# A change to a kernel

A Trainium2 kernel in raw Bass. Each change is traced through the code before it is run; then its result is given, and at the end why.

## The inputs

From the reference program:

~~~python
kernel_name = 'mk_xattn_ffn_d1_seqx_r8_776fa1'
_drawn_inputs = setup_inputs
def setup_inputs(seed: int=0):
    np.random.seed(seed)
    _w = jnp.asarray
    def _rec_inputs():
        import jax
        import jax.numpy as jnp
        _rk = jax.random.key(seed)
        x = 7.22e-05 + 1 * jax.random.normal(jax.random.fold_in(_rk, 1), (16, 128, 256), jnp.float32)
        _lenS = 128 - jax.random.randint(jax.random.fold_in(_rk, 7), (16,), 0, max(1, 128 // 4) + 1, jnp.int32)
        _lenS2 = 128 - jax.random.randint(jax.random.fold_in(_rk, 8), (16,), 0, max(1, 128 // 4) + 1, jnp.int32)
        _ctx_512P = jax.random.normal(jax.random.fold_in(_rk, 11), (16, 16, 64), jnp.float32)
        _ctx_512c = jax.random.dirichlet(jax.random.fold_in(_rk, 511), 0.3 * jnp.ones((16,), jnp.float32), (16, 128))
        _ctx_512t = jnp.einsum('bsk,bkd->bsd', _ctx_512c, _ctx_512P)
        _ctx_512t = _ctx_512t * jax.lax.rsqrt(jnp.mean(jnp.square(_ctx_512t)) + 1e-12) * 0.953939
        ctx_512 = -0.000514642 + 1.00011 * (_ctx_512t + 0.3 * jax.random.normal(jax.random.fold_in(_rk, 611), (16, 128, 64), jnp.float32))
        return (x, ctx_512)
    x, ctx_512 = _rec_inputs()
    def _L0_xattn_setup():
        import jax, jax.numpy as jnp
        import numpy as np
        import math
        NUM_Q_HEADS = 32
        NUM_KV_HEADS = 8
        key = jax.random.key(seed)
        k1, k2, k3 = jax.random.split(key, 3)
        B, S, E = (2, 256, 256)
        kv_E = NUM_KV_HEADS * (E // NUM_Q_HEADS)
        q = jax.random.normal(k1, (B, S, E), dtype=jnp.float32)
        k = jax.random.normal(k2, (B, S, kv_E), dtype=jnp.float32)
        v = jax.random.normal(k3, (B, S, kv_E), dtype=jnp.float32)
        return {'q': q, 'k': k, 'v': v}
    _L0_xattn_all = _L0_xattn_setup()
    _L0_xattn_in = {k: v for k, v in _L0_xattn_all.items() if k in ()}
    del _L0_xattn_all
    def _L0_ffn_setup():
        import jax, jax.numpy as jnp
        import numpy as np
        NUM_ACT = 2
        key = jax.random.key(seed)
        k1, k2, k3, k4, k5 = jax.random.split(key, 5)
        B, S, D, I, E = (4, 64, 256, 512, 8)
        x = jax.random.normal(k1, (B, S, D), dtype=jnp.float32)
        gate_w = jax.random.normal(k2, (E, D), dtype=jnp.float32) * 0.02
        w1 = jax.random.normal(k3, (E, I, D), dtype=jnp.float32) * 0.02
        w2 = jax.random.normal(k4, (E, D, I), dtype=jnp.float32) * 0.02
        w3 = jax.random.normal(k5, (E, I, D), dtype=jnp.float32) * 0.02
        return {'x': x, 'gate_w': gate_w, 'w1': w1, 'w2': w2, 'w3': w3}
    _L0_ffn_all = _L0_ffn_setup()
    _L0_ffn_in = {k: v for k, v in _L0_ffn_all.items() if k in ('gate_w', 'w1', 'w2', 'w3')}
    del _L0_ffn_all
    return {'x': x, 'ctx_512': ctx_512, 'L0_ffn_gate_w': _L0_ffn_in['gate_w'], 'L0_ffn_w1': _L0_ffn_in['w1'], 'L0_ffn_w2': _L0_ffn_in['w2'], 'L0_ffn_w3': _L0_ffn_in['w3']}
def setup_inputs(seed=0):
    import zlib
    import numpy as np
    out = dict(_drawn_inputs(seed))
    spreads = {}
    factors = {'L0_ffn_gate_w': 5.254, 'L0_ffn_w1': 4.615, 'L0_ffn_w2': 4.568, 'L0_ffn_w3': 4.567}
    for name, (base, spread) in spreads.items():
        noise = np.random.default_rng([zlib.crc32(name.encode()), seed]).standard_normal(out[name].shape)
        drawn = base * np.exp(spread * noise) if base else spread * noise
        out[name] = jnp.asarray(drawn.astype(out[name].dtype))
    for name, factor in factors.items():
        out[name] = (out[name] * factor).astype(out[name].dtype)
    return out
~~~

## The kernel

This version passes the check below. Parts that the changes do not touch are left out, as marked.

~~~python
from contextlib import ExitStack
import concourse.bass as bass
from concourse import mybir
from concourse.bass import IndirectOffsetOnAxis
ALU = mybir.AluOpType
ACT = mybir.ActivationFunctionType
AX = mybir.AxisListType
F32 = mybir.dt.float32
BF16 = mybir.dt.bfloat16
F32R = mybir.dt.float32r
I32 = mybir.dt.int32
U32 = mybir.dt.uint32
P = 128
B, D, KV, G, HD = 16, 256, 8, 4, 8
H = KV * G
T = B * P
E, F, TOPK = 8, 512, 2
KC, FC = D // P, F // P
EPS = 1e-5
SCALE = 1.0 / float(HD) ** 0.5
TERMS = [(0, 0), (1, 0), (2, 0), (0, 1), (1, 1), (0, 2)]
RUNS = [(0, 3), (24, 2), (40, 1)]
K_RUNS = [(0, 3), (3, 2), (5, 1)]
QK_ROWS = len(TERMS) * HD
NEG_ROW = P - 3
QUAD = 4
STRIP = P // QUAD
ROUNDS = KV // QUAD
HALF = STRIP // ROUNDS
KV_AT = [2 * (k % QUAD) + k // QUAD for k in range(KV)]
XR, KR, VR, QR = 8, 4, 3, 4
GROUPS = [(0, 1), (1, 4), (4, 8), (8, 12), (12, 16)]
UNITS = [(b, b + 2) for b in range(0, B - 2, 2)] + [(B - 2, B - 1), (B - 1, B)]
LAST = len(UNITS) - 1
def rows_gone(p):
    return sum(16 * TOPK * (hi - lo) for lo, hi in UNITS[p % 2:p + 1:2])
PAIR_OF_ONES = 1 + 0x3F80 / 2 ** 23
FILL = (1, 0, 1, 1, 1, 0, 1, 1)
REGION = T + P
RW = D + 2
SPLIT, EARLY = 512, 5
NT = (TOPK * T + E * (P - 1)) // P
RING = 4
C_ID, C_TRI, C_ONE, C_IOTA, C_BASE, C_TILE, C_END = 0, 128, 256, 384, 392, 400, 400 + NT
def constants():
    import numpy as np
    c = np.zeros((P, C_END), np.float32)
    p = np.arange(P)
    c[:, C_ID:C_ID + P] = np.eye(P)
    c[:, C_TRI:C_TRI + P] = p[:, None] < p[None, :]
    c[:, C_ONE:C_ONE + P] = 1.0
    c[:, C_IOTA:C_IOTA + E] = np.arange(E)
    c[:, C_BASE:C_BASE + E] = np.arange(E) * REGION
    c[:, C_TILE:C_TILE + NT] = np.arange(NT) * P
    i = (np.arange(B + 1)[None, :] * P + p[:, None]).astype(np.int32)
    return c, i
def build(nc, x, kT, v, gateT, w1T, w3T, w2T, cf, ci, out):
    kparts_d = nc.dram_tensor("kparts_d", (3, B * HD, KV * P), BF16, kind="Internal").ap()
    qparts_d = nc.dram_tensor("qparts_d", (B, KC, 3, P, P), BF16, kind="Internal").ap()
    slots_d = nc.dram_tensor("slots_d", (E * REGION + P, RW), F32, kind="Internal").ap()
    with ExitStack() as ctx:
        attention = ExitStack()
        def sb(name, shape, dt=F32):
            return ctx.enter_context(nc.sbuf_tensor(name, shape, dt))
        def sb1(name, shape, dt=F32):
            return attention.enter_context(nc.sbuf_tensor(name, shape, dt))
        def sem(name):
            return ctx.enter_context(nc.semaphore(name))
        def sems(name, n):
            return [sem(f"{name}{i}") for i in range(n)]
        w2 = sb("w2", [P, E * FC * D])
        gate = sb("gate", [P, KC, E])
        cst = sb("cst", [P, C_END])
        tok_id = sb("tok_id", [P, B + 1], I32)
        ident = cst[:, C_ID:C_ID + P]
        identb = sb("identb", [P, P], BF16)
        trib = sb("trib", [P, P], BF16)
        onesb = sb("onesb", [P, P], BF16)
        pad = sb("pad", [P, RW])
        cnti = sb("cnti", [P, 2, E], I32)
        ntl = sb("ntl", [P, E])
        cum = sb("cum", [P, E])
        ge = sb("ge", [P, NT, E])
        gn = sb("gn", [P, NT, E])
        te = sb("te", [P, NT])
        nx = sb("nx", [P, E])
        ta = sb("ta", [P, NT])
        row0 = sb("row0", [P, NT], I32)
        texp = sb("texp", [P, NT], I32)
        dst = sb("dst", [P, E], I32)
        w13 = sb1("w13", [P, 2, E * KC * F])
        early = sb1("early", [P, EARLY * SPLIT])
        qst_raw = sb1("qst", [P, QR * H * P // 2])
        prob = sb1("prob", [P, KV, G * P])
        qst = qst_raw[:, :].bitcast(BF16).rearrange("p (r h s) -> p r h s", r=QR, h=H)
        staging = prob[:, :, :].rearrange("p k n -> p (k n)")
# ... lines 97 to 146 left out
        bank = [ctx.enter_context(nc.psum_tensor(f"bank{i}", [P, 512], F32)) for i in range(8)]
# ... lines 148 to 181 left out
        R_LG, R_TOP, R_DLT, R_IDX, R_IDF, R_HOT = 1, 3, 4, 6, 7, 8
        ROOT0, ROOT = 11, 3
        W_PIECES = 8
        N_SPLIT = 2 * E * KC * F // SPLIT
        def split_column(m):
            return m // (N_SPLIT // 2), (m % (N_SPLIT // 2)) * SPLIT
        FIRST = RING + 1
        ROLLED = (NT - FIRST - 1) // RING
# ... lines 190 to 197 left out
        def known_below(j, n):
            return isinstance(j, int) and j < n
        def ring_count(j, r):
            return (j - r) * (16 // RING)
# ... lines 202 to 206 left out
        def held_x(b):
            return xin[:, b, :] if b < XR else xin2[:, b - XR, :]
# ... lines 209 to 211 left out
            def load_x(b):
                sp.dma_start(held_x(b), x[b * P:(b + 1) * P, :]).then_inc(in_x[b], 16)
# ... lines 214 to 220 left out
            def store_k(j):
                sp.wait_ge(k_split, (1, 3, 4)[j])
                sp.dma_start(kparts_d[j], kp[:, j, :]).then_inc(kparts_out, 16)
# ... lines 224 to 410 left out
        def _(pool):
# ... lines 412 to 440 left out
            def add_res(b):
                pool.wait_ge(y_step, 2 * b + 2)
                if b >= XR:
                    pool.wait_ge(in_res[b % 2], 16 * ((b - XR) // 2 + 1))
                if b >= 2:
                    pool.wait_ge(x2_out[b % 2], 16 * (b // 2))
                    pool.wait_ge(norm2, b - 1)
                pool.tensor_tensor(x2[:, b % 2, :], att[:, :], xin[:, b, :] if b < XR else xres[:, b % 2, :], ALU.add).then_inc(x2_ready, 1)
            def put_tokens(p):
                lo, hi = UNITS[p]
                if 2 <= p < LAST:
                    pool.wait_ge(rows_out[p % 2], rows_gone(p - 2))
                held = rows[:, lo % 4:lo % 4 + hi - lo, :, D:D + 1].rearrange("p u k o -> p u (k o)")
                pool.tensor_copy(held.bitcast(I32), tok_id[:, lo:hi, None].broadcast_to((P, hi - lo, TOPK)))\
                    .then_inc(tok_put, 1)
            def add_seen(p):
                pool.wait_ge(route, ROUTE * (p + 1))
                if p >= 1:
                    pool.wait_ge(rank_ready, p)
                lo, hi = UNITS[p]
                for b in range(lo, hi):
                    pool.wait_ge(seen_ready, b + 1)
                    pool.tensor_tensor(seen[:, (p + 1) % 2, :], seen[:, (p + (b > lo)) % 2, :], hotb[:, b - lo, :],
                                       ALU.add).then_inc(seen_ready, 1)
            def scatter(p, u):
                lo, hi = UNITS[p]
                if u == 0:
                    pool.wait_ge(pos_step, POS * (p + 1))
                    pool.wait_ge(row_copied[p % 3], 16 * (p // 3 + 1))
                    pool.wait_ge(w_step, 3 * (p + 1))
                    pool.wait_ge(tok_put, p + 1)
                for k in range(TOPK):
                    n = TOPK * u + k
                    pool.indirect_dma_start(
                        slots_d, IndirectOffsetOnAxis(ap=slot[:, p % 3, n:n + 1], axis=0),
                        rows[:, lo % 4 + u, k, :], None).then_inc(rows_out[p % 2], 16)
# ... lines 477 to 484 left out
            def root_rows(n):
                if n == 2:
                    pool.memset(mhalf[:, :], -0.5).then_inc(half, 1)
                    pool.wait_ge(half, 1)
                pool.wait_ge(guess1, n + 3)
                root(rs1, mv1, *GROUPS[n], n - 2, root1)
            def root_unit(p):
                pool.wait_ge(eps2, p + 1)
                root(rs2, mv2, *UNITS[p], p, root2)
# ... lines 494 to 499 left out
            def split_lo(n):
                w, c = split_column(n)
                pool.wait_ge(hi_done, n + 1)
                pool.tensor_tensor(wlo[:, w, c:c + SPLIT], w13[:, w, c:c + SPLIT],
                                   whi[:, w, c:c + SPLIT], ALU.subtract).then_inc(lo_pool, 1)
            clear_q(0, 0)
            clear_q(1, 0)
            q_residual2(0)
            clear_q(2, 1)
            q_residual2(1)
            clear_q(3, 2)
            q_residual2(2)
            root_rows(2)
            clear_small()
            for i in range(-2, B):
                if i % 2 == 1 and 0 <= i + 1 < B:
                    neg_split(i + 1, 3)
                if i % 2 == 0 and 0 <= i + 1 < B:
                    neg_split(i + 1, 3)
                if i == 4:
                    split_lo(1)
                if i % 2 == 1 and 0 <= i - 3 < B - 2:
                    root_unit((i - 3) // 2)
                if i % 2 == 1 and 0 <= i - 5 < B - 2:
                    scatter((i - 5) // 2, 0)
                if i == 6:
                    root_rows(4)
                if i == 6:
                    split_lo(2)
                if i % 2 == 1 and 0 <= i - 1 < B:
                    add_res(i - 1)
                if i % 2 == 1 and 0 <= i - 5 < B - 2:
                    scatter((i - 5) // 2, 1)
                if i % 2 == 0 and 0 <= i - 1 < B:
                    add_res(i - 1)
                if i % 2 == 0 and 3 <= i + 5 < B:
                    q_residual2(i + 5)
                if i % 2 == 0 and 0 <= i - 4 < B - 2:
                    add_seen((i - 4) // 2)
                if i % 2 == 1 and 0 <= i + 2 < B:
                    neg_split(i + 2, 0)
                if i == 7:
                    split_lo(4)
                if i % 2 == 0 and 0 <= i + 2 < B:
                    neg_split(i + 2, 0)
                if i % 2 == 0 and 0 <= i + 2 < B:
                    neg_split(i + 2, 1)
                if i % 2 == 1 and 0 <= i + 2 < B:
                    neg_split(i + 2, 1)
                if i % 2 == 1 and 3 <= i + 5 < B:
                    q_residual2(i + 5)
                if i % 2 == 0 and 0 <= i + 2 < B:
                    neg_split(i + 2, 2)
                if i % 2 == 1 and 0 <= i + 2 < B:
                    neg_split(i + 2, 2)
                if i % 2 == 1 and 0 <= i - 3 < B - 2:
                    put_tokens((i - 3) // 2)
                if i == 1:
                    root_rows(3)
            root_unit(7)
            add_res(15)
            root_unit(8)
            add_seen(6)
            put_tokens(7)
            scatter(6, 0)
            scatter(6, 1)
            put_tokens(8)
            add_seen(7)
            scatter(7, 0)
            scatter(8, 0)
            pool.wait_ge(pads_out, 16 * (E + 2))
            for u in range(2):
                pool.wait_ge(x2_out[u], 16 * B // 2)
            def add_out(j, r4):
                pool.wait_ge(y2_read, j + 1)
                pool.wait_ge(meta_done, j + 1)
                pool.indirect_dma_start(
                    out, IndirectOffsetOnAxis(ap=meta[:, r4, 0:1].bitcast(I32), axis=0),
                    ys[:, r4, :], None, compute_op=ALU.add).then_inc(added[r4], 16)
            for j in range(NT):
                if j >= 1:
                    pool.wait_ge(added[(j - 1) % RING], ring_count(j - 1, (j - 1) % RING) + 16)
                add_out(j, j % RING)
        @block.tensor
        def _(pe):
            pe.wait_ge(in_id, 16)
            def q_transpose(b, turned, negated, ranked):
                pe.wait_ge(norm1, b + 1)
                if turned >= 0:
                    pe.wait_ge(q_res, turned + 1)
                if negated >= 0:
                    pe.wait_ge(negT_read, negated + 1)
                if ranked >= 0:
                    pe.wait_ge(pos_step, POS * ranked + 1)
                for c in range(KC):
                    m = pe.transpose(ps_a[:, c * P:(c + 1) * P], xn1[:, b % 2, c * P:(c + 1) * P], ident)
                m.then_inc(qT_ready, 1)
            def score_group(n):
                b, g = n // KV, n % KV
                if g == 0:
                    pe.wait_ge(qst_in[b % QR], 16 * len(RUNS) * (b // QR + 1))
                    pe.wait_ge(kst_in[b % KR], 16 * (len(K_RUNS) * (b // KR + 1) + (3 if b % KR == 0 else 0)))
                if n >= 3:
                    pe.wait_ge(max_done, n - 2)
                for _ in range(FILL[g]):
                    pe.matmul(ps_s[n % 3][:, :], qst[0:NEG_ROW, b % QR, G * g, :], kst[0:NEG_ROW, b % KR, 0:G * P],
                              start=True, stop=True)
                for h in range(G * g, G * g + G):
                    m = pe.matmul(ps_s[n % 3][:, (h % G) * P:(h % G + 1) * P], qst[0:NEG_ROW, b % QR, h, :],
                                  kst[0:NEG_ROW, b % KR, g * P:(g + 1) * P], start=True, stop=True)
                m.then_inc(s_ready, 1)
            def neg_transpose(b, turned, negated, ranked):
                pe.wait_ge(neg_step, 4 * b + 4)
                if b == 0:
                    pe.wait_ge(cast_b, 2)
                if turned >= 0:
                    pe.wait_ge(q_res, turned + 1)
                if negated >= 0:
                    pe.wait_ge(negT_read, negated + 1)
                if ranked >= 0:
                    pe.wait_ge(pos_step, POS * ranked + 1)
                pe.transpose(ps_a[0:3 * H, 0:P // 2].bitcast(BF16), negp[:, b % 2].rearrange("p j h -> p (j h)"),
                             identb[:, :]).then_inc(negT_ready, 1)
            def e_products(b, k):
                if k == 0:
                    pe.wait_ge(neg_in[b % QR], 16 * (b // QR + 1))
# ... lines 626 to 628 left out
                pe.matmul(ps_e[k % 2][:, :], kst[:, b % KR, kv * P:(kv + 1) * P],
                          qst[:, b % QR, kv * G:(kv + 1) * G, :].rearrange("p h s -> p (h s)"),
                          start=True, stop=True).then_inc(e_ready, 1)
            def pv(b, r):
                if r == 0:
                    pe.wait_ge(in_v[b % VR], 16 * (b // VR + 1))
                    if b >= 1:
                        pe.wait_ge(oT_read, b)
                pe.wait_ge(exp_done, KV * b + (r + 1) * QUAD)
                for j in range(QUAD):
                    k = r * QUAD + j
                    m = pe.matmul(ps_o[j * STRIP:(j + 1) * STRIP, :], vblk[:, b % VR, k, :], prob[:, k, :],
                                  start=(r == 0), stop=(r == ROUNDS - 1))
                m.then_inc(pv_done, 1)
            def y_transpose(b, shown, copied, routed):
                pe.wait_ge(oT_read, b + 1)
                if shown >= 0:
                    pe.wait_ge(y_step, 2 * shown + 2)
                if copied >= 0:
                    pe.wait_ge(xT2_read, copied + 1)
                if routed >= 0:
                    pe.wait_ge(route, ROUTE * routed + R_LG)
                for g in range(G):
                    m = pe.transpose(ps_b[:, g * P:(g + 1) * P], oT[:, g * P:(g + 1) * P], ident)
                m.then_inc(y_ready, 1)
            def x2_transpose(p, shown, copied, routed):
                lo, hi = UNITS[p]
                pe.wait_ge(norm2, hi)
                if shown >= 0:
                    pe.wait_ge(y_step, 2 * shown + 2)
                if copied >= 0:
                    pe.wait_ge(xT2_read, copied + 1)
                if routed >= 0:
                    pe.wait_ge(route, ROUTE * routed + R_LG)
                for b in range(lo, hi):
                    for c in range(KC):
                        m = pe.transpose(ps_b[:, ((b - lo) * KC + c) * P:((b - lo) * KC + c + 1) * P],
                                         rows[:, b % 4, 0, c * P:(c + 1) * P], ident)
                m.then_inc(xT2_ready, 1)
            def logits(p, shown):
                pe.wait_ge(xT2_read, p + 1)
                if p == 0:
                    pe.wait_ge(in_small, 32)
                if shown >= 0:
                    pe.wait_ge(y_step, 2 * shown + 2)
                lo, hi = UNITS[p]
                for u in range(hi - lo):
                    for c in range(KC):
                        m = pe.matmul(ps_b[:, u * E:(u + 1) * E], xn2T[:, u, c, :], gate[:, c, :],
                                      start=(c == 0), stop=(c == KC - 1))
                m.then_inc(lg_ready, 1)
            def ranks(p, turned, negated, ranked):
                lo, hi = UNITS[p]
                pe.wait_ge(route, ROUTE * (p + 1))
                pe.wait_ge(seen_ready, lo + 1)
                if p == 0:
                    pe.wait_ge(const_b, 2)
                if turned >= 0:
                    pe.wait_ge(q_res, turned + 1)
                if negated >= 0:
                    pe.wait_ge(negT_read, negated + 1)
                if ranked >= 0:
                    pe.wait_ge(pos_step, POS * ranked + 1)
                for u in range(hi - lo):
                    held = ps_a[:, u * E:(u + 1) * E]
                    pe.matmul(held, trib[:, :], hotb[:, u, :], start=True, stop=False)
                    if u == 1:
                        pe.matmul(held, onesb[:, :], hotb[:, 0, :], start=False, stop=False)
                    m = pe.matmul(held, onesb[:, :], seen[:, p % 2, :], start=False, stop=True)
                m.then_inc(rank_ready, 1)
# ... lines 699 to 702 left out
            for i in range(-2, B):
                if i >= 0:
                    e_products(i, 0)
                if 8 * i + 17 < KV * B:
                    score_group(8 * i + 17)
                if i >= 0:
                    e_products(i, 1)
                if i % 2 == 1 and 0 <= i - 5 < B - 2:
                    ranks((i - 5) // 2, max(2, min(i + 4, B - 1)), min(i, B - 1), (i - 7) // 2)
                if i % 2 == 0 and 0 <= i - 4 < B - 2:
                    logits((i - 4) // 2, min(i - 2, B - 1))
                if i % 2 == 1 and 0 <= i - 1 < B:
                    pv(i - 1, 1)
                if 8 * i + 18 < KV * B:
                    score_group(8 * i + 18)
                if i >= 0:
                    e_products(i, 2)
                if i % 2 == 0 and 0 <= i - 1 < B:
                    pv(i - 1, 1)
                if 8 * i + 19 < KV * B:
                    score_group(8 * i + 19)
                if i >= 0:
                    e_products(i, 3)
                if i % 2 == 0 and 0 <= i + 1 < B:
                    neg_transpose(i + 1, max(2, min(i + 4, B - 1)), min(i, B - 1), (i - 6) // 2)
                if i % 2 == 1 and 0 <= i + 1 < B:
                    neg_transpose(i + 1, max(2, min(i + 4, B - 1)), min(i, B - 1), (i - 5) // 2)
                if 8 * i + 20 < KV * B:
                    score_group(8 * i + 20)
                if i >= 0:
                    e_products(i, 4)
                if i % 2 == 0 and 0 <= i - 1 < B:
                    y_transpose(i - 1, min(i - 2, B - 1), (i - 4) // 2, (i - 4) // 2)
                if i % 2 == 1 and 0 <= i - 1 < B:
                    y_transpose(i - 1, min(i - 2, B - 1), (i - 5) // 2, (i - 5) // 2)
                if 8 * i + 21 < KV * B:
                    score_group(8 * i + 21)
                if i % 2 == 0 and 3 <= i + 5 < B:
                    q_transpose(i + 5, max(2, min(i + 4, B - 1)), min(i + 1, B - 1), (i - 6) // 2)
                if i >= 0:
                    e_products(i, 5)
                if i % 2 == 1 and 3 <= i + 5 < B:
                    q_transpose(i + 5, max(2, min(i + 4, B - 1)), min(i + 1, B - 1), (i - 5) // 2)
                if 8 * i + 22 < KV * B:
                    score_group(8 * i + 22)
                if i >= 0:
                    e_products(i, 6)
                if 8 * i + 23 < KV * B:
                    score_group(8 * i + 23)
                if i % 2 == 1 and 0 <= i < B:
                    pv(i, 0)
                if i % 2 == 0 and 0 <= i < B:
                    pv(i, 0)
                if i >= 0:
                    e_products(i, 7)
                if 8 * i + 24 < KV * B:
                    score_group(8 * i + 24)
                if i % 2 == 1 and 0 <= i - 3 < B - 2:
                    x2_transpose((i - 3) // 2, min(i - 1, B - 1), (i - 5) // 2, (i - 5) // 2)
            logits(6, 14)
            pv(15, 1)
            y_transpose(15, 14, 6, 6)
            x2_transpose(7, 15, 6, 6)
            logits(7, 15)
            ranks(6, 15, 15, 5)
            x2_transpose(8, 15, 7, 7)
            logits(8, 15)
            ranks(7, 15, 15, 6)
            ranks(8, 15, 15, 7)
            for n, held in enumerate((seen[:, LAST % 2, :], hotb[:, 0, :])):
                m = pe.matmul(ps_b[:, 0:E], onesb[:, :], held, start=(n == 0), stop=(n == 1))
            m.then_inc(cnt_ready, 1)
            pe.wait_ge(table, TABLE)
            pe.wait_ge(in_w2, 16 * W_PIECES)
            def tile_transpose(j, r4):
                pe.wait_ge(xs_in[r4], ring_count(j, r4) + 16)
                if not known_below(j, 1):
                    pe.wait_ge(xhi_done, j)
                    pe.wait_ge(xlo_done, j)
                for c in range(KC):
                    m = pe.transpose(ps_x[:, c * P:(c + 1) * P], xs[:, r4, c * P:(c + 1) * P], ident)
                m.then_inc(xT_ready, 1)
            def tile_h(j, u, w, e, bank_, done, used):
                pe.wait_ge(xhi_done, j + 1)
                if not known_below(j, 2):
                    pe.wait_ge(used, j - 1)
                for x_, w_ in ((xhi, whi), (xhi, wlo), (xlo, whi)):
                    if w_ is wlo and known_below(j, 1):
                        pe.wait_ge(lo_pool, 3)
                        pe.wait_ge(lo_late, (w + 1) * (N_SPLIT // 2) - 3)
                    if x_ is xlo:
                        pe.wait_ge(xlo_done, j + 1)
                    for c in range(KC):
                        m = pe.matmul(bank_[u][:, :], x_[:, u, c * P:(c + 1) * P],
                                      w_[:, w, bass.ds(e * (KC * F) + c * F, F)],
                                      start=(w_ is whi and x_ is xhi and c == 0), stop=(x_ is xlo and c == KC - 1))
                m.then_inc(done, 1)
            def g_transpose(j, u):
                pe.wait_ge(g_done, j + 1)
                if not known_below(j, 1):
                    pe.wait_ge(gT_read, j)
                for c in range(FC):
                    m = pe.transpose(ps_g[:, c * P:(c + 1) * P], gat[:, u, c * P:(c + 1) * P], ident)
                m.then_inc(gT_ready, 1)
            def tile_y(j, u, e):
                pe.wait_ge(gT_read, j + 1)
                if not known_below(j, 1):
                    pe.wait_ge(y2_read, j)
                for c in range(FC):
                    m = pe.matmul(ps_y[:, 0:D], gT[:, c, :], w2[:, bass.ds(e * (FC * D) + c * D, D)],
                                  start=(c == 0), stop=(c == FC - 1))
                m.then_inc(y2_ready, 1)
            def expert(j):
                return pe.value_load(texp[0:1, bass.ds(j, 1)], min_val=0, max_val=E - 1)
            def tile(j, u, r4):
                e = expert(j)
                tile_h(j, u, 0, e, ps_h1, h1_ready, sil_done)
                if not known_below(j, 1):
                    g_transpose(j - 1, 1 - u)
                tile_h(j, u, 1, e, ps_h3, h3_ready, g_done)
                if not (isinstance(j, int) and j == NT - 1):
                    tile_transpose(j + 1, (r4 + 1) % RING)
                if not known_below(j, 1):
                    tile_y(j - 1, 1 - u, expert(j - 1))
            tile_transpose(0, 0)
            tile_loop(pe, tile)
# ... lines 829 to 831 left out
        def _(act):
# ... lines 833 to 836 left out
            def load_x(b):
                act.dma_start(held_x(b), x[b * P:(b + 1) * P, :]).then_inc(in_x[b], 16)
# ... lines 839 to 859 left out
            def q_part2(b):
                act.wait_ge(q_res, b + 1)
                act.activation(qp[:, b % 2, :, 1, :], qres[:, :, :], ACT.Copy).then_inc(q_part, 1)
            def copy_oT(b):
                act.wait_ge(pv_done, ROUNDS * (b + 1))
                if b >= 1:
                    act.wait_ge(y_ready, b)
                act.activation(oT[:, :], ps_o[:, :], ACT.Copy).then_inc(oT_read, 1)
            def copy_x2T(p):
                n = (UNITS[p][1] - UNITS[p][0]) * D
                act.wait_ge(xT2_ready, p + 1)
                if p >= 1:
                    act.wait_ge(lg_ready, p)
                act.activation(xn2T[:, :, :, :].rearrange("p u c s -> p (u c s)")[:, 0:n], ps_b[:, 0:n], ACT.Copy)\
                    .then_inc(xT2_read, 1)
# ... lines 875 to 880 left out
            def split_hi(n):
                w, c = split_column(n)
                piece, r = n // 2, (n - EARLY) // 4
                act.wait_ge(in_w13[piece % 2], 16 * (piece // 2 + 1))
                if r >= QR:
                    act.wait_ge(pv_done, ROUNDS * B)
                elif r >= 0:
                    act.wait_ge(e_ready, 8 * (max(b for b in range(B) if b % QR == r) + 1))
                act.activation(whi[:, w, c:c + SPLIT], w13[:, w, c:c + SPLIT], ACT.Copy).then_inc(hi_done, 1)
            def normal1(b):
# ... lines 891 to 897 left out
                act.activation(xn1[:, b % 2, :].rearrange("p (c d h) -> p c h d", c=KC, d=HD),
                               held_x(b).rearrange("p (c h d) -> p c h d", c=KC, d=HD),
                               ACT.Identity, scale=rs1[:, 1, b:b + 1], bias=rs1[:, 4, b:b + 1]).then_inc(norm1, 1)
            def normal2(b):
                p = min(b // 2, B // 2 - 1 + b % 2)
                act.wait_ge(root2, ROOT * (LAST + 1 if b == B - 1 else p + 1))
                if 2 <= p < LAST:
                    act.wait_ge(rows_out[p % 2], rows_gone(p - 2))
                    act.wait_ge(xT2_ready, p - 1)
                act.activation(rows[:, b % 4, 0, 0:D], x2[:, b % 2, :], ACT.Identity, scale=rs2[:, 1, b:b + 1],
                               bias=rs2[:, 4, b:b + 1]).then_inc(norm2, 1)
            def weight_exp(p):
                act.wait_ge(route, ROUTE * p + R_DLT)
                if p >= 1:
                    act.wait_ge(w_step, 3 * p)
                n = UNITS[p][1] - UNITS[p][0]
                act.activation(dlt[:, 1, 0:n], dlt[:, 0, 0:n], ACT.Exp).then_inc(w_exp, 1)
# ... lines 915 to 931 left out
            for i in range(-2, B):
# ... lines 933 to 938 left out
                if i % 2 == 1 and 0 <= i - 1 < B:
                    copy_oT(i - 1)
                if i == 2:
                    split_hi(0)
                if i == 14:
                    split_hi(6)
                if i == 4:
                    split_hi(2)
                if i >= 0:
                    exps(i, 2)
                if i % 2 == 0 and 0 <= i - 1 < B:
                    copy_oT(i - 1)
                if i % 2 == 1 and 0 <= i + 1 < B:
                    copy_negT(i + 1)
                if i % 2 == 0 and 0 <= i - 4 < B - 2:
                    weight_exp((i - 4) // 2)
                if i == 3:
                    split_hi(1)
                if i % 2 == 0 and 0 <= i + 1 < B:
                    copy_negT(i + 1)
                if i >= 0:
                    exps(i, 3)
                if i >= 0:
                    exps(i, 4)
                if i == 5:
                    split_hi(4)
                if i % 2 == 1 and 0 <= i - 3 < B - 2:
                    normal2(i - 3)
                if i % 2 == 1 and 3 <= i + 5 < B:
                    q_part1(i + 5)
                if i % 2 == 0 and 3 <= i + 5 < B:
                    q_part1(i + 5)
                if i >= 0:
                    exps(i, 5)
                if i % 2 == 1 and 0 <= i - 3 < B - 2:
                    normal2(i - 2)
                if i % 2 == 0 and 3 <= i + 5 < B:
                    q_part2(i + 5)
                if i == 14:
                    split_hi(7)
                if i >= 0:
                    exps(i, 6)
                if i % 2 == 0 and 3 <= i + 6 < B:
                    normal1(i + 6)
                if i % 2 == 1 and 3 <= i + 5 < B:
                    q_part2(i + 5)
                if i >= 0:
                    exps(i, 7)
                if i % 2 == 1 and 0 <= i - 3 < B - 2:
                    copy_x2T((i - 3) // 2)
                if i == 12:
                    split_hi(5)
                if i % 2 == 1 and 3 <= i + 6 < B:
                    normal1(i + 6)
                if i == 15:
                    split_hi(9)
                if i == 14:
                    split_hi(8)
            split_hi(10)
            split_hi(11)
            split_hi(12)
            copy_oT(15)
            split_hi(13)
            weight_exp(6)
            split_hi(14)
            split_hi(15)
            normal2(14)
            split_hi(16)
            copy_x2T(7)
            split_hi(17)
            split_hi(18)
            split_hi(19)
            split_hi(20)
            weight_exp(7)
            normal2(15)
            split_hi(21)
            copy_x2T(8)
            split_hi(22)
            split_hi(23)
            split_hi(24)
            split_hi(25)
            split_hi(26)
            split_hi(27)
            split_hi(28)
            weight_exp(8)
            split_hi(29)
            split_hi(30)
            split_hi(31)
            def copy_xhi(j, u):
                act.wait_ge(xT_ready, j + 1)
                if not known_below(j, 2):
                    act.wait_ge(h3_ready, j - 1)
                act.activation(xhi[:, u, :], ps_x[:, 0:D], ACT.Copy).then_inc(xhi_done, 1)
            def silu(j, u):
                act.wait_ge(h1_ready, j + 1)
                if not known_below(j, 1):
                    act.wait_ge(g_done, j)
                act.activation(sil, ps_h1[u][:, :], ACT.Silu).then_inc(sil_done, 1)
            def copy_gT(j):
                act.wait_ge(gT_ready, j + 1)
                if not known_below(j, 1):
                    act.wait_ge(y2_ready, j)
                act.activation(gT.rearrange("p c s -> p (c s)"), ps_g[:, :], ACT.Copy).then_inc(gT_read, 1)
            def tile(j, u, r4):
                silu(j, u)
                if not known_below(j, 1):
                    copy_gT(j - 1)
                if not (isinstance(j, int) and j == NT - 1):
                    copy_xhi(j + 1, 1 - u)
            pad_experts(act, 1)
            copy_xhi(0, 0)
            tile_loop(act, tile)
            copy_gT(NT - 1)
            for r4 in range(RING):
                act.wait_ge(added[r4], 16 * len(range(r4, NT, RING)))
        @block.vector
        def _(dve):
            def stats(n, src, st, mv, done):
                dve.bn_stats(st, src).then_inc(done, 1)
                dve.wait_ge(done, 2 * n + 1)
                dve.bn_aggr(mv, st).then_inc(done, 1)
            def stats1(b):
                dve.wait_ge(in_x[b], 16)
                stats(b, held_x(b), stat1[:, b, :], mv1[:, b, :], ln1)
            def stats2(b):
                dve.wait_ge(x2_ready, b + 1)
                stats(b, x2[:, b % 2, :], stat2[:, b, :], mv2[:, b, :], ln2)
            def add_eps(rs, mv, lo, hi, done):
                dve.tensor_scalar(rs[:, 0, lo:hi], mv[:, lo:hi, 1], EPS, None, ALU.add).then_inc(done, 1)
            def first_guess(rs, lo, hi, n, done):
                dve.wait_ge(done, n)
                dve.tensor_scalar(rs[:, 1, lo:hi].bitcast(I32), rs[:, 0, lo:hi].bitcast(I32), -0.5,
                                  float(0x5F3759DF), ALU.mult, ALU.add).then_inc(done, 1)
            def guess_rows(n):
                lo, hi = GROUPS[n]
                dve.wait_ge(ln1, 2 * hi)
                add_eps(rs1, mv1, lo, hi, guess1)
                if n < 2:
                    first_guess(rs1, lo, hi, 2 * n + 1, guess1)
            def guess_unit(p):
                lo, hi = UNITS[p]
                dve.wait_ge(ln2, 2 * hi)
                add_eps(rs2, mv2, lo, hi, eps2)
# ... lines 1082 to 1101 left out
            def maxima(n):
# ... lines 1103 to 1106 left out
                dve.tensor_reduce(negm[:, b % 2, g * G:(g + 1) * G],
                                  ps_s[(8 * b + g) % 3][:, :].rearrange("p (h t) -> p h t", h=G), AX.X, ALU.max,
                                  negate=True).then_inc(max_done, 1)
            def normalise(b, k):
                y = ps_b[:, :].rearrange("p (g k c) -> p g k c", g=G, k=KV)
                r = rden[:, :].rearrange("p (g k) -> p g k", g=G)
                if k == 0:
                    dve.wait_ge(y_ready, b + 1)
                    dve.reciprocal(r, y[:, :, :, HD]).then_inc(y_step, 1)
                    return
                dve.wait_ge(y_step, 2 * b + 1)
                if b >= 1:
                    dve.wait_ge(x2_ready, b)
                dve.tensor_tensor(att[:, :].rearrange("p (k g d) -> p g k d", g=G, d=HD),
                                  y[:, :, :, 0:HD], r[:, :, :, None].broadcast_to((P, G, KV, HD)), ALU.mult)\
                    .then_inc(y_step, 1)
            def read_logits(p):
                n = ROUTE * p
                dve.wait_ge(lg_ready, p + 1)
                dve.tensor_copy(lg[:, :, :].rearrange("p u e -> p (u e)"), ps_b[:, 0:2 * E]).then_inc(route, 1)
                dve.wait_ge(route, n + R_LG)
                dve.max(top[:, 0, :], lg[:, 0, :]).then_inc(route, 1)
                dve.max(top[:, 1, :], lg[:, 1, :]).then_inc(route, 1)
            def choose(p):
                n = ROUTE * p
                dve.wait_ge(route, n + R_TOP)
                if p >= 1:
                    dve.wait_ge(w_exp, p)
                dve.tensor_tensor(dlt[:, 0, :], top[:, :, 1], top[:, :, 0], ALU.subtract).then_inc(route, 1)
                for u in range(2):
                    dve.max_index(topi[:, u, :], top[:, u, :], lg[:, u, :]).then_inc(route, 1)
                dve.wait_ge(route, n + R_IDX)
                dve.tensor_copy(topf[:, :, :], topi[:, :, 0:TOPK]).then_inc(route, 1)
            def mark(p):
                n = ROUTE * p
                dve.wait_ge(route, n + R_IDF)
                if p >= 1:
                    dve.wait_ge(pos_step, POS * (p - 1) + 2)
                dve.tensor_tensor(hot[:, :, :, :].rearrange("p u k e -> p (u k) e"),
                                  cst[:, None, C_IOTA:C_IOTA + E].broadcast_to((P, 2 * TOPK, E)),
                                  topf[:, :, :].rearrange("p u k -> p (u k)")[:, :, None]
                                  .broadcast_to((P, 2 * TOPK, E)), ALU.is_equal).then_inc(route, 1)
                dve.wait_ge(route, n + R_HOT)
                if p >= 1:
                    dve.wait_ge(seen_ready, UNITS[p][0] + 1)
                    dve.wait_ge(rank_ready, p)
                dve.tensor_tensor(hotb[:, :, :], hot[:, :, 0, :], hot[:, :, 1, :], ALU.add).then_inc(route, 1)
            def split_lo(n):
                w, c = split_column(n)
                dve.wait_ge(hi_done, n + 1)
                dve.tensor_tensor(wlo[:, w, c:c + SPLIT], w13[:, w, c:c + SPLIT],
                                  whi[:, w, c:c + SPLIT], ALU.subtract).then_inc(lo_late, 1)
            def weigh(p):
                lo, hi = UNITS[p]
                held = rows[:, lo % 4:lo % 4 + hi - lo]
                dve.wait_ge(w_exp, p + 1)
                if 2 <= p < LAST:
                    dve.wait_ge(rows_out[p % 2], rows_gone(p - 2))
                dve.tensor_scalar(dlt[:, 2, 0:hi - lo], dlt[:, 1, 0:hi - lo], 1.0, None, ALU.add).then_inc(w_step, 1)
                dve.wait_ge(w_step, 3 * p + 1)
                dve.reciprocal(held[:, :, 0, D + 1], dlt[:, 2, 0:hi - lo]).then_inc(w_step, 1)
                dve.wait_ge(w_step, 3 * p + 2)
                dve.tensor_tensor(held[:, :, 1, D + 1], dlt[:, 1, 0:hi - lo], held[:, :, 0, D + 1], ALU.mult)\
                    .then_inc(w_step, 1)
            def pad_rows():
                dve.wait_ge(cnt_ready, 1)
                dve.tensor_tensor(dst[:, :], ps_b[:, 0:E], cst[:, C_BASE:C_BASE + E], ALU.add).then_inc(table, DST)
            def place(p):
                n = POS * p
                dve.wait_ge(rank_ready, p + 1)
                dve.tensor_tensor(pos[:, :, :], ps_a[:, 0:2 * E].rearrange("p (u e) -> p u e", u=2),
                                  cst[:, None, C_BASE:C_BASE + E].broadcast_to((P, 2, E)), ALU.add)\
                    .then_inc(pos_step, 1)
                dve.wait_ge(pos_step, n + 1)
                dve.tensor_tensor(posk[:, :, :, :], hot[:, :, :, :],
                                  pos[:, :, None, :].broadcast_to((P, 2, TOPK, E)), ALU.mult).then_inc(pos_step, 1)
                dve.wait_ge(pos_step, n + 2)
                if p >= 3:
                    dve.wait_ge(rows_out[(p - 3) % 2], rows_gone(p - 3))
                with nc.allow_low_precision(reason="slot numbers are whole and below 2**24"):
                    dve.tensor_reduce(slot[:, p % 3, :], posk[:, :, :, :].rearrange("p u k e -> p (u k) e"),
                                      AX.X, ALU.add).then_inc(pos_step, 1)
# ... lines 1189 to 1221 left out
            for i in range(-2, B):
# ... lines 1223 to 1226 left out
                if i % 2 == 1 and 0 <= i - 5 < B - 2:
                    place((i - 5) // 2)
                if 8 * i + 18 < KV * B:
                    maxima(8 * i + 18)
                if i == 2:
                    split_lo(0)
                if i == 5:
                    guess_rows(4)
                if i % 2 == 0 and 0 <= i - 4 < B - 2:
                    choose((i - 4) // 2)
                if 8 * i + 19 < KV * B:
                    maxima(8 * i + 19)
                if i % 2 == 1 and 0 <= i - 1 < B:
                    normalise(i - 1, 0)
                if 8 * i + 20 < KV * B:
                    maxima(8 * i + 20)
                if i == 14:
                    split_lo(5)
                if i % 2 == 0 and 0 <= i - 1 < B:
                    normalise(i - 1, 0)
                if i == 15:
                    split_lo(7)
                if 8 * i + 21 < KV * B:
                    maxima(8 * i + 21)
                if i % 2 == 0 and 0 <= i - 4 < B - 2:
                    mark((i - 4) // 2)
                if i % 2 == 0 and 3 <= i + 5 < B:
                    q_residual1(i + 5)
                if i % 2 == 0 and 0 <= i - 1 < B:
                    normalise(i - 1, 1)
                if i % 2 == 1 and 3 <= i + 5 < B:
                    q_residual1(i + 5)
                if i % 2 == 1 and 0 <= i - 1 < B:
                    normalise(i - 1, 1)
                if 8 * i + 22 < KV * B:
                    maxima(8 * i + 22)
                if 8 * i + 23 < KV * B:
                    maxima(8 * i + 23)
                if i % 2 == 0 and 0 <= i - 1 < B:
                    stats2(i - 1)
                if i % 2 == 1 and 8 <= i + 11 < B:
                    stats1(i + 11)
                if 8 * i + 24 < KV * B:
                    maxima(8 * i + 24)
                if i == 5:
                    split_lo(3)
                if i % 2 == 1 and 0 <= i - 1 < B:
                    stats2(i - 1)
                if i % 2 == 0 and 0 <= i - 4 < B - 2:
                    weigh((i - 4) // 2)
                if i % 2 == 0 and 0 <= i - 2 < B - 2:
                    guess_unit((i - 2) // 2)
                if i == 1:
                    guess_rows(3)
                if i % 2 == 0 and 8 <= i + 11 < B:
                    stats1(i + 11)
                if i == 14:
                    split_lo(6)
            split_lo(8)
            read_logits(6)
            split_lo(9)
            guess_unit(7)
            choose(6)
            split_lo(10)
            split_lo(11)
            normalise(15, 0)
            mark(6)
            normalise(15, 1)
            stats2(15)
            guess_unit(8)
            weigh(6)
            split_lo(12)
            read_logits(7)
            choose(7)
            place(6)
            split_lo(13)
            mark(7)
            split_lo(14)
            split_lo(15)
            split_lo(16)
            place(7)
            split_lo(17)
            read_logits(8)
            weigh(7)
            choose(8)
            mark(8)
            weigh(8)
            place(8)
            pad_rows()
            step = [DST]
            def link(ins):
                step[0] += 1
                ins.then_inc(table, 1)
                dve.wait_ge(table, step[0])
            bc = (P, NT, E)
            link(dve.tensor_scalar(cnti[:, 0, :], ps_b[:, 0:E], float(P - 1), None, ALU.add))
            link(dve.tensor_scalar(cnti[:, 1, :], cnti[:, 0, :], -P, None, ALU.bitwise_and))
            link(dve.tensor_copy(ntl[:, :], cnti[:, 1, :]))
            link(dve.tensor_tensor_scan(cum[:, :], cst[:, C_ONE:C_ONE + E], ntl[:, :], 0.0, ALU.mult, ALU.add))
            first_rows = cst[:, C_TILE:C_TILE + NT]
            link(dve.tensor_tensor(ge[:, :, :], first_rows[:, :, None].broadcast_to(bc),
                                   cum[:, None, :].broadcast_to(bc), ALU.is_ge))
            link(dve.tensor_scalar(nx[:, :], ntl[:, :], -1.0, float(REGION), ALU.mult, ALU.add))
            link(dve.tensor_tensor(gn[:, :, :], ge[:, :, :], nx[:, None, :].broadcast_to(bc), ALU.mult))
            link(dve.tensor_reduce(ta[:, :], gn[:, :, :], AX.X, ALU.add))
            link(dve.tensor_tensor(ta[:, :], ta[:, :], first_rows, ALU.add))
            link(dve.tensor_scalar(row0[:, :], ta[:, :], float(E * REGION), None, ALU.min))
            link(dve.tensor_reduce(te[:, :], ge[:, :, :], AX.X, ALU.add))
            link(dve.tensor_scalar(texp[:, :], te[:, :], float(E - 1), None, ALU.min))
            split_lo(18)
            split_lo(19)
            split_lo(20)
            split_lo(21)
            split_lo(22)
            split_lo(23)
            split_lo(24)
            split_lo(25)
            split_lo(26)
            split_lo(27)
            split_lo(28)
            split_lo(29)
            split_lo(30)
            split_lo(31)
            def copy_meta(j, r4):
                dve.wait_ge(xs_in[r4], ring_count(j, r4) + 16)
                if not known_below(j, RING):
                    dve.wait_ge(added[r4], ring_count(j, r4))
                dve.tensor_copy(meta[:, r4, :], xs[:, r4, D:D + 2]).then_inc(meta_done, 1)
            def gate_h(j, u):
                dve.wait_ge(sil_done, j + 1)
                dve.wait_ge(h3_ready, j + 1)
                if not known_below(j, 2):
                    dve.wait_ge(gT_ready, j - 1)
                dve.tensor_tensor(gat[:, u, :], ps_h3[u][:, :], sil, ALU.mult).then_inc(g_done, 1)
            def scale_y(j, r4):
                dve.wait_ge(y2_ready, j + 1)
                dve.wait_ge(meta_done, j + 1)
                if not known_below(j, RING):
                    dve.wait_ge(added[r4], ring_count(j, r4))
                dve.tensor_scalar(ys[:, r4, :], ps_y[:, 0:D], meta[:, r4, 1:2], None, ALU.mult).then_inc(y2_read, 1)
            def copy_xlo(j, u):
                dve.wait_ge(xhi_done, j + 1)
                if not known_below(j, 2):
                    dve.wait_ge(h3_ready, j - 1)
                dve.tensor_tensor(xlo[:, u, :], ps_x[:, 0:D], xhi[:, u, :], ALU.subtract).then_inc(xlo_done, 1)
            def tile(j, u, r4):
                gate_h(j, u)
                if not (isinstance(j, int) and j == NT - 1):
                    copy_xlo(j + 1, 1 - u)
                copy_meta(j, r4)
                if not known_below(j, 1):
                    scale_y(j - 1, (r4 - 1) % RING)
            copy_xlo(0, 0)
            tile_loop(dve, tile)
            scale_y(NT - 1, (NT - 1) % RING)
def kernel(x, ctx_512, L0_ffn_gate_w, L0_ffn_w1, L0_ffn_w2, L0_ffn_w3):
    import numpy as np
    import concourse.bacc as bacc
    from concourse.bass_utils import run_bass_kernel_spmd
    x, c = np.asarray(x), np.asarray(ctx_512)
    gw, w1, w2, w3 = (np.asarray(a) for a in (L0_ffn_gate_w, L0_ffn_w1, L0_ffn_w2, L0_ffn_w3))
    def up(w):
        return w.reshape(E, F, KC, P).transpose(3, 0, 2, 1).reshape(P, E * KC * F)
    def lay_values(c):
        strips = np.zeros((T, KV, STRIP), np.float32)
        for k, kv in enumerate(KV_AT):
            first = k // QUAD * HALF
            strips[:, k, first:first + HD] = c.reshape(T, KV, HD)[:, kv]
# ... lines 1395 to 1410 left out
    args = [nc.dram_tensor(n, a.shape, mybir.dt.from_np(a.dtype), kind="ExternalInput").ap()
            for n, a in arrays.items()]
    out = nc.dram_tensor("out_rows", (T + P, D), F32, kind="ExternalOutput").ap()
# ... lines 1414 to 1417 left out
~~~

## The check

Each version is built for the chip and then run in the instruction-level simulator with its race detector on. The run must end, and the outputs must be finite and agree with the reference within bounds. A version can fail by a data race, a semaphore race, a deadlock, NaN or inf, wrong values, a read of memory that it has not written, or a refusal by the build. The simulator fills memory that was never written with NaN and refuses most reads of bytes that still belong to an earlier tile.

## Change 1, to the kernel above

~~~diff
--- before.py
+++ after.py
@@ -35,7 +35,7 @@
 def rows_gone(p):
     return sum(16 * TOPK * (hi - lo) for lo, hi in UNITS[p % 2:p + 1:2])
 PAIR_OF_ONES = 1 + 0x3F80 / 2 ** 23
-FILL = (1, 0, 1, 1, 1, 0, 1, 1)
+FILL = (1, 0, 0, 1, 0, 0, 1, 0)
 REGION = T + P
 RW = D + 2
 SPLIT, EARLY = 512, 5
@@ -558,13 +558,13 @@
                     root_rows(3)
             root_unit(7)
             add_res(15)
+            add_seen(6)
             root_unit(8)
-            add_seen(6)
             put_tokens(7)
             scatter(6, 0)
+            add_seen(7)
             scatter(6, 1)
             put_tokens(8)
-            add_seen(7)
             scatter(7, 0)
             scatter(8, 0)
             pool.wait_ge(pads_out, 16 * (E + 2))
@@ -759,8 +759,8 @@
                     score_group(8 * i + 24)
                 if i % 2 == 1 and 0 <= i - 3 < B - 2:
                     x2_transpose((i - 3) // 2, min(i - 1, B - 1), (i - 5) // 2, (i - 5) // 2)
+            pv(15, 1)
             logits(6, 14)
-            pv(15, 1)
             y_transpose(15, 14, 6, 6)
             x2_transpose(7, 15, 6, 6)
             logits(7, 15)
@@ -994,33 +994,33 @@
                     split_hi(9)
                 if i == 14:
                     split_hi(8)
+            copy_oT(15)
             split_hi(10)
             split_hi(11)
+            normal2(14)
+            weight_exp(6)
             split_hi(12)
-            copy_oT(15)
+            copy_x2T(7)
             split_hi(13)
-            weight_exp(6)
             split_hi(14)
+            weight_exp(7)
             split_hi(15)
-            normal2(14)
+            normal2(15)
             split_hi(16)
-            copy_x2T(7)
+            copy_x2T(8)
             split_hi(17)
             split_hi(18)
             split_hi(19)
             split_hi(20)
-            weight_exp(7)
-            normal2(15)
             split_hi(21)
-            copy_x2T(8)
             split_hi(22)
             split_hi(23)
             split_hi(24)
             split_hi(25)
+            weight_exp(8)
             split_hi(26)
             split_hi(27)
             split_hi(28)
-            weight_exp(8)
             split_hi(29)
             split_hi(30)
             split_hi(31)
@@ -1282,37 +1282,32 @@
                     stats1(i + 11)
                 if i == 14:
                     split_lo(6)
+            guess_unit(7)
             split_lo(8)
             read_logits(6)
+            choose(6)
+            normalise(15, 0)
+            normalise(15, 1)
+            mark(6)
             split_lo(9)
-            guess_unit(7)
-            choose(6)
-            split_lo(10)
-            split_lo(11)
-            normalise(15, 0)
-            mark(6)
-            normalise(15, 1)
             stats2(15)
             guess_unit(8)
-            weigh(6)
-            split_lo(12)
             read_logits(7)
             choose(7)
             place(6)
-            split_lo(13)
+            weigh(6)
             mark(7)
-            split_lo(14)
-            split_lo(15)
-            split_lo(16)
-            place(7)
-            split_lo(17)
+            split_lo(10)
+            split_lo(11)
+            split_lo(12)
+            weigh(7)
             read_logits(8)
-            weigh(7)
             choose(8)
             mark(8)
+            pad_rows()
+            place(7)
             weigh(8)
             place(8)
-            pad_rows()
             step = [DST]
             def link(ins):
                 step[0] += 1
@@ -1333,6 +1328,11 @@
             link(dve.tensor_scalar(row0[:, :], ta[:, :], float(E * REGION), None, ALU.min))
             link(dve.tensor_reduce(te[:, :], ge[:, :, :], AX.X, ALU.add))
             link(dve.tensor_scalar(texp[:, :], te[:, :], float(E - 1), None, ALU.min))
+            split_lo(13)
+            split_lo(14)
+            split_lo(15)
+            split_lo(16)
+            split_lo(17)
             split_lo(18)
             split_lo(19)
             split_lo(20)
~~~

### Trace

1. Hunks in order.
- `FILL`: fewer throwaway matmuls into `ps_s` in `score_group`.
- Pool tail: `add_seen(6)` goes before `root_unit(8)`, `add_seen(7)` before `scatter(6, 1)`. Touches `seen`, `seen_ready`, `rows_out`.
- PE tail: `pv(15, 1)` before `logits(6, 14)`. Touches `ps_o`, `ps_b`.
- ACT tail: `copy_oT`, `normal2`, `weight_exp` and `copy_x2T` move forward among the `split_hi` calls.
- DVE tail: new order of route and place work. `mark(8)` and `pad_rows()` now precede `place(7)`. Touches `route`, `pos_step`, `table`, `hot`, `hotb`.
- DVE: `split_lo(13)` to `split_lo(17)` move behind the table chain.

2. `FILL`. Does any score depend on a filler? Each filler has `start=True` over the full `ps_s[n % 3]`, and all four head matmuls follow with `start=True` over their own 128 columns. With a count of 0 at g=2, 4 or 7, columns 0 to 511 are still all written, and `m` is always a head matmul. Scores are unchanged.

3. PE and ACT tails. `pv(15, 1)` waits for `exp_done` 8*15+8 = 128, which the loop's `exps` should supply; their bodies are left out. `logits(6, 14)` waits for `xT2_read` 7 from `copy_x2T(6)` in ACT's loop at i=15, and `y_step` 30 from `normalise(14, 1)` at DVE i=15. `copy_oT(15)` waits for `pv_done` 32 and `y_ready` 15, both before any moved ACT item. `normal2(14)` needs `root2` = 3*8 from `root_unit(7)`, fed by `guess_unit(7)`, now first in DVE's tail. `weight_exp(6)` needs `choose(6)`, which follows `read_logits(6)`. No cycle here.

4. DVE tail, unit 6. `normalise(15, 0)` needs `y_ready` 16; `y_transpose(15, 14, 6, 6)` needs `route` at ROUTE*6+1, supplied by the earlier `read_logits(6)`. `mark(6)` waits for `pos_step` at POS*5+2. The loop's last `place` is at i=15, `place(5)`, so that is met. `stats2(15)` needs `x2_ready` 16 from `add_res(15)`, which needs `y_step` 32: both `normalise(15, ...)` calls come before.

5. Unit 7. `read_logits(7)` needs `logits(7, 15)`, which follows `copy_x2T(7)`; that needs `norm2` 15 through `x2_transpose(7, ...)`. `choose(7)` needs `w_exp` 7. `place(6)` needs `rank_ready` 7; `ranks(6, 15, 15, 5)` needs `seen_ready` 13 and `pos_step` POS*5+1, both met. `weigh(6)` needs `w_exp` 7. `mark(7)` waits for `pos_step` POS*6+2, met by `place(6)`, for `seen_ready` 15 from `add_seen(6)`, and for `rank_ready` 7. It goes through.

6. Pool beside this. `add_seen(6)` waits for `route` ROUTE*7, given by `mark(6)`, which does not depend on `root_unit(8)`. Then `root_unit(8)` needs `eps2` 9 from `guess_unit(8)`. `scatter(6, 0)` needs `w_step` 21 from `weigh(6)`. `add_seen(7)` needs ROUTE*8 from `mark(7)`. These close, apart from row copies whose lines are left out.

7. Unit 8. `weigh(7)` needs `w_exp` 8; `weight_exp(7)` waits for `w_step` 21, given by `weigh(6)`. `read_logits(8)` needs `lg_ready` 9: `x2_transpose(8, 15, 7, 7)` needs `norm2` 16, `xT2_read` 8 and the route count of `read_logits(7)`. All can be had. `choose(8)` needs `w_exp` 8.

8. Does `mark(8)` start? Its lines: `if p >= 1: dve.wait_ge(pos_step, POS * (p - 1) + 2)`. With p=8 this is POS*7+2. `place` makes three increments per unit, and its own waits `n + 1` and `n + 2` count from `n = POS * p`, so POS is 3 and the target is 23. Places 0 to 6 have run, so `pos_step` is 21. The printed increments are all in `place`, and `place(7)` now stands after `mark(8)` and `pad_rows()` on the same DVE queue. Formerly `place(7)` preceded `read_logits(8)`. DVE thus waits for an increment that only its own later instructions make.

9. Is there a second cycle at `pad_rows`? It waits for `cnt_ready` 1. PE issues that matmul after `ranks(8, 15, 15, 7)`, whose `pe.wait_ge(pos_step, POS * ranked + 1)` asks for 22. That too needs `place(7)`, behind `pad_rows()`. The moved call would close a cycle between PE and DVE even if `mark(8)` were let through.

10. The moved `split_lo(13..17)` still run in ascending order on DVE, with hi counts that ACT supplies independently. On DVE `lo_late` reaches its total before the expert tiles, so these alone do no harm.

11. Weighing: the wait in `mark(8)` is unsatisfiable on every schedule, and it is met before `pad_rows`. The pool's `scatter(7, 0)` and PE's `ranks(8, ...)` would then starve as well. No printed line shows an earlier fault. The forecast is a hang in the routing tail.

Verdict before the run: it deadlocks (chance of passing: 2 in 100).

### Result

The version deadlocked.

~~~text
DeadlockException: Deadlock detected!
simulate(): machine quiescent with 6 timeline(s) still parked — deadlock:
  Core 0: DVE waits for an instruction of its own.
  The program has branches, so an instruction said to be still to come may never run.
  Core 0: DVE is stuck at I-6283 (TensorTensor, kernel.py:1145): pos_step (Sem190) is 21 and must be >= 23. DVE I-6291 (TensorTensor, kernel.py:1177) would add 1, but comes 4 instructions after this wait, on the same engine; 5 more instructions would add to it.
  Core 0: SP is stuck at I-432 (TensorLoad, kernel.py:205): table (Sem192) is 0 and must be >= 1. DVE I-6289 (TensorTensor, kernel.py:1173) would add 1, but comes 3 instructions after I-6283, where DVE is stuck; 12 more instructions would add to it.
  Core 0: PE is stuck at I-3155 (EventSemaphore, just before kernel.py:694): route (Sem185) is 79 and must be >= 81. DVE I-6283 (TensorTensor, kernel.py:1145) would add 1, but DVE is stuck at it; 1 more instruction would add to it.
  Core 0: ACT is stuck at I-5214 (TensorLoad, kernel.py:205): table (Sem192) is 0 and must be >= 1. DVE I-6289 (TensorTensor, kernel.py:1173) would add 1, but comes 3 instructions after I-6283, where DVE is stuck; 12 more instructions would add to it.
  Core 0: PL is stuck at I-1247 (EventSemaphore, just before kernel.py:474): pos_step (Sem190) is 21 and must be >= 24. DVE I-6291 (TensorTensor, kernel.py:1177) would add 1, but comes 4 instructions after I-6283, where DVE is stuck; 5 more instructions would add to it.
~~~

## Trying a fix

Steps 8 and 9 found this fault. DVE is stuck at I-6283 in `mark(8)`: `pos_step` is 21 and must be >= 23, while I-6291 in the later `place(7)` would raise it. The change put `place(7)` too late; it must precede `mark(8)`, which also frees PE before `pad_rows()`.

~~~diff
--- before.py
+++ after.py
@@ -1304,7 +1304,7 @@
             read_logits(8)
             choose(8)
+            place(7)
             mark(8)
             pad_rows()
-            place(7)
             weigh(8)
             place(8)
~~~

`place(7)` needs `rank_ready` 8 from `ranks(7, 15, 15, 6)`, which does not need `mark(8)`. It brings `pos_step` to 24, enough for `mark(8)` and for the 22 in `ranks(8, 15, 15, 7)`, so `cnt_ready` can follow before `pad_rows()`. `place(8)` may stay behind that, since nothing counted there needs it. The left-out pad and row copies, now relatively earlier or later, are the remaining risk. Chance of passing: 88 in 100.

The patched version passed the check.

The pass confirms that the order `place(7)`, `mark(8)`, `pad_rows()` runs to the end with right values; it was not run on a chip. The patch cures the fault and leaves every wait as it was. It gives up only the placing of `mark(8)` and `pad_rows()` ahead of `place(7)`; `pad_rows()` still precedes `weigh(8)` and `place(8)`. The change's other hunks passed together with the patch, so none is proven alone.

## Why change 1 failed

The rule, from the Trainium skill on PSUM, is that VectorE's queue is strict FIFO; its page on debugging hangs lists unsatisfiable waits as a cause. Before the change `place(7)` stood ahead of `read_logits(8)`, so the wait in `mark(8)` was met in queue order. Dropping the wait from the failing order would be no cure: `mark(8)` would overwrite `hot` before unit 7's multiply in `place(7)` has read it. A chip would hang too (not run).

The trace in hindsight. The forecast was right, and step 8 decided it. Step 9's second cycle holds by the code but was not reached: PE stopped earlier, at its wait on `route`. The patched version does not have it, since `place(7)` precedes `pad_rows()`. Steps 3 and 6 leaned on the left-out bodies of `exps` and the row copies. DVE's arrival at `mark(8)` settles that its own earlier waits were met, and the pass of the patched version that the rest of the tail closes too. Step 10 is wrong that ACT supplies the hi counts independently: `split_hi(15)` to `split_hi(17)` stand behind `weight_exp(7)`, which waits for `w_step` 21 from DVE's `weigh(6)`. That call comes earlier on DVE, so the step's conclusion stands. The failing run did not test the values after `FILL` in step 2; the patched version's outputs agreed with the reference.

To carry over. When calls are reordered within one engine's queue, compute each cumulative semaphore target of a call that now stands ahead of another, and confirm that those of the needed increments that only its own engine makes come from calls still in front of it. Then check waits reached through another engine, as with `pad_rows()` and `ranks(8, 15, 15, 7)` here.
